# A change to a kernel

A Trainium2 kernel in Tile for eight cores. Each change is traced through the code before it is run; then its result is given, and at the end why.

## The inputs

From the reference program:

~~~python
kernel_name = 'mk_pixart_resid_d1_seqx_r2_bda9a6'
~~~

The reference program's inputs, by name, type and shape, before any split over the cores:

~~~text
x: bfloat16 [4, 1024, 512]
cond_1024: bfloat16 [4, 512]
ctx_1024: bfloat16 [4, 1024, 512]
L0_xcond_q_mu: bfloat16 [1, 1, 512]
L0_xcond_q_logsig: bfloat16 [1, 1, 512]
L0_xcond_lnkv_g: bfloat16 [512]
L0_xcond_lnkv_b: bfloat16 [512]
L0_xcond_lnq_g: bfloat16 [512]
L0_xcond_lnq_b: bfloat16 [512]
L0_xcond_lnm_g: bfloat16 [512]
L0_xcond_lnm_b: bfloat16 [512]
L0_xcond_lnp_g: bfloat16 [512]
L0_xcond_lnp_b: bfloat16 [512]
L0_xcond_wk: bfloat16 [512, 512]
L0_xcond_bk: bfloat16 [512]
L0_xcond_wv: bfloat16 [512, 512]
L0_xcond_bv: bfloat16 [512]
L0_xcond_wq: bfloat16 [512, 512]
L0_xcond_bq: bfloat16 [512]
L0_xcond_wu: bfloat16 [512, 512]
L0_xcond_bu: bfloat16 [512]
L0_xcond_w1: bfloat16 [512, 512]
L0_xcond_b1: bfloat16 [512]
L0_xcond_w2: bfloat16 [512, 512]
L0_xcond_b2: bfloat16 [512]
L0_ffn_w_router: bfloat16 [512]
L0_ffn_W_qkv: bfloat16 [1536, 512]
L0_ffn_W_out: bfloat16 [512, 512]
L0_ffn_g1: bfloat16 [512]
L0_ffn_g2: bfloat16 [512]
L0_ffn_W1: bfloat16 [1365, 512]
L0_ffn_W2: bfloat16 [1365, 512]
L0_ffn_W3: bfloat16 [512, 1365]
~~~

## The kernel

This version passes the check below. Parts that the changes do not touch are left out, as marked.

~~~python
import numpy as np
import ml_dtypes
from concourse import mybir, bass
from concourse.libnrt import TRN2_NUM_CORES_PER_NODE, PhysicalAddress, get_dma_mask_from_physical, logical_to_physical_core_id
from concourse.kernels.custom_comms.operand import DstId, remote_transfer
F32 = mybir.dt.float32
BF = mybir.dt.bfloat16
F16 = mybir.dt.float16
U32 = mybir.dt.uint32
A = mybir.AluOpType
AF = mybir.ActivationFunctionType
AX = mybir.AxisListType.X
# ... lines 13 to 15 left out
SC = float(np.float32(512.0 ** 0.5))
E_LOG = float(14 * np.log(2.0))
VS = float(2.0 ** 14)
EPS_A = 1e-8
# ... lines 20 to 31 left out
def _tables():
    p = np.arange(128)
    cols = []
    tie = []
    for r in range(8):
# ... lines 37 to 39 left out
        for kb in range(4):
            row = b * 1024 + h * 512 + kb * 128 + p
            t[:, 1 + 2 * kb] = row // 64
            t[:, 2 + 2 * kb] = row % 64
        t[0, 9] = 1.0
        t[:, 272:280] = p[:, None] + 128 * np.arange(8)[None, :]
        t[1, 10] = 1.0
# ... lines 47 to 57 stand in the diff
    for arm in tc.SwitchCoreId([mybir.EngineType.Pool], n=NODE):
        lg = arm.logical
        r = lg % 8
        taken = 0
        tr = []
        for src, dst, tgt, n, sem in plan(r):
            pd = logical_to_physical_core_id(lg - r + tgt, arm.node_id_4, trn_type="TRN2")
            free = get_dma_mask_from_physical(arm.pa.phys, pd) & ~taken
            mine = [e for e in range(16) if free >> e & 1][:n]
            assert len(mine) == n
            m = sum(1 << e for e in mine)
            taken |= m
            pa = PhysicalAddress.from_phys(pd)
            tr.append(remote_transfer(dst_ids=[DstId(rid=pa.rid, pnc=pa.pnc)], dma_engine_mask=m,
                                      remote_sem=sem.sem, src=src, dst=dst))
        cc.remote_dma_fused(tr)
        if after is not None and r == 0:
            after()
def kernel(tc, ins, outs):
    nc = tc.nc
    out = outs[0]
    V, S, G, PE = nc.vector, nc.scalar, nc.gpsimd, nc.tensor
    X = {k.replace("L0_xcond_", "").replace("L0_ffn_", "f_"): v for k, v in ins.items()}
    groups = [list(range(8))]
    tcols, ttie = _tables()
    tab = nc.inline_tensor(tcols, name="core_cols")
# ... lines 84 to 95 stand in the diff
        bp = pbm.__enter__()
        pam = tc.sbuf_pool(name="phasea", bufs=1)
        ap = pam.__enter__()
        def C(shape, dt, name):
            return cp.tile(shape, dt, name=name)
        def CA(shape, dt, name):
            return ap.tile(shape, dt, name=name)
        def CB(shape, dt, name):
            return bp.tile(shape, dt, name=name)
        def pa(name="pa"):
# ... lines 106 to 178 stand in the diff
        V.memset(ones16[:], 1.0)
        ones2 = C([2, 128], F16, "ones2")
        V.memset(ones2[:], 1.0)
        onesf = C([128, 128], F32, "onesf")
        V.memset(onesf[:], 1.0)
        id16 = C([128, 128], F16, "id16")
        V.tensor_copy(id16[:], idf[:])
        idb = C([128, 128], BF, "idb")
        V.tensor_copy(idb[:], idf[:])
        PT = psT.tile([128, 2, 4, 128], F16, name="PT")
        ptn = [0]
        def rstd(ve, name):
            rs = sp.tile([128, 1], F32, name="rs" + name, tag="rs")
            G.tensor_tensor(rs[:], ve, mhalf[:, 0:1], op=A.pow)
            return rs
        def bn_ln(src, name):
            st = sp.tile([128, 6], F32, name="st" + name, tag="st")
            V.bn_stats(st[:], src)
            mv = sp.tile([128, 2], F32, name="mv" + name, tag="mv")
            V.bn_aggr(mv[:], st[:])
            ve = sp.tile([128, 1], F32, name="ve" + name, tag="ve")
            V.tensor_scalar(ve[:], mv[:, 1:2], LN_EPS, None, op0=A.add)
            return mv[:, 0:1], rstd(ve[:], name)
        def sq_ln(src, ssum, name, want_var=False):
            nm = sp.tile([128, 2], F32, name="nm" + name, tag="nm")
            V.tensor_scalar(nm[:, 0:1], ssum, -1.0 / 512, None, op0=A.mult)
            ss = sp.tile([128, 1], F32, name="ssq" + name, tag="ssq")
            jk = wp.tile([128, 512], BF, name="jk", tag="jk")
            S.activation(jk[:], src, AF.Square, bias=nm[:, 0:1], accum_out=ss[:])
            ve = sp.tile([128, 1], F32, name="ve" + name, tag="ve")
            V.tensor_scalar(ve[:], ss[:], 1.0 / 512, LN_EPS, op0=A.mult, op1=A.add)
            return nm[:, 0:1], rstd(ve[:], name), ss
        def transpose_to(src16, dst_ap, name, eng):
            k = ptn[0]
            ptn[0] = 1 - k
            for c in range(4):
                PE.transpose(PT[:, k, c, :], src16[:, c * 128:(c + 1) * 128], id16[:])
            if eng == "v":
                V.tensor_copy(dst_ap, PT[:, k])
            else:
                S.copy(dst_ap, PT[:, k])
        zT = [CB([128, 4, 256], F16, "zT%d" % g) for g in range(2)]
        slots = [CB([128, 512], F32, "slots%d" % kb) for kb in range(4)]
        def make_z(kb, ssum, eng):
            nm, rs, _ = sq_ln(slots[kb][:], ssum, "z")
            z = wp.tile([128, 512], F16, name="z", tag="z")
# ... lines 225 to 230 stand in the diff
        colv = C([128, 32], F32, "colv")
        V.tensor_copy(colv[:, 0:nr], pcol[:, 0:nr])
        colb = C([128, 32], BF, "colb")
        V.tensor_copy(colb[:, 0:nr], pcol[:, 0:nr])
        col = {n: colv[:, 4 * i:4 * i + 4] for i, n in enumerate(names)}
        cbf = {n: colb[:, 4 * i:4 * i + 4] for i, n in enumerate(names)}
        M16 = CA([128, 4, 512], F16, "M16")
        N16 = ap.tile([128, 4, 512], F16, name="N16", tag="wkT")
        def fold(dst, lT, r):
            for i in range(4):
                p = pa("fold")
                for c in range(4):
# ... lines 243 to 267 stand in the diff
                PE.matmul(pbk[:, j:j + 1], lhsT=wqT[:, c, j * 128:(j + 1) * 128], rhs=cbf["bk"][:, c:c + 1], start=c == 0, stop=c == 3)
        bK = C([128, 4], F32, "bK")
        V.tensor_copy(bK[:], pbk[:, 0:4])
        KT = CB([128, 4, 1024], F16, "KT")
        Vp = CB([128, 8, 512], F16, "Vp")
# ... lines 273 to 277 left out
                V.tensor_scalar(KT[:, j, q * 512:(q + 1) * 512], p[:], bK[:, j:j + 1], col["lnq_g"][:, j:j + 1], op0=A.add, op1=A.mult)
        els = wp.tile([128, 512], F32, name="els", tag="t")
        S.activation(els[:], q_ls[:], AF.Exp)
        def slot_init(kb):
            mu, rs = bn_ln(xb[:, kb, :], "x")
            t = wp.tile([128, 512], F32, name="t", tag="s1")
            V.scalar_tensor_tensor(t[:], xb[:, kb, :], mu, els[:], op0=A.subtract, op1=A.mult)
            ssum = sp.tile([128, 1], F32, name="ssum", tag="ssum")
            V.scalar_tensor_tensor(slots[kb][:], t[:], rs[:], q_mu[:], op0=A.mult, op1=A.add, accum_out=ssum[:])
            make_z(kb, ssum[:], "s")
        kproj(0)
        slot_init(0)
        slot_init(1)
# ... lines 291 to 296 stand in the diff
            V.tensor_copy(h[:], src)
            l = wp.tile([2, 512], F32, name=name + "_l", tag="s2")
            V.tensor_tensor(l[:], src, h[:], op=A.subtract)
            V.tensor_scalar(l[:], l[:], tcl[0:2, 10:11], None, op0=A.mult)
            V.scalar_tensor_tensor(dst, h[:], tcl[0:2, 9:10], l[:], op0=A.mult, op1=A.add)
        bv2 = CA([128, 4, 2], BF, "bv2")
        V.tensor_copy(bv2[:], cbf["bv"].rearrange("p (c o) -> p c o", o=1).broadcast_to([128, 4, 2]))
# ... lines 304 to 310 left out
        def vproj(nb):
            p = pa("pv")
            for c in range(4):
                PE.matmul(p[:], lhsT=xinT[:, c, nb * 128:(nb + 1) * 128], rhs=N16[:, c, :], start=c == 0, stop=False)
            PE.matmul(p[:], lhsT=ones2[:], rhs=bV[:], start=False, stop=True)
            if nb % 2:
# ... lines 317 to 323 stand in the diff
                PE.matmul(ps2[0:2, :], lhsT=ones16[:], rhs=Vp[:, nb, :], start=nb == 0, stop=nb == 7)
# ... lines 325 to 336 stand in the diff
        pb = psD.tile([128, 8], F32, name="pb", tag="dn")
        for f in range(4):
# ... lines 339 to 346 stand in the diff
                PE.transpose(p12[:, 4 * w_ + c, 0:85], tlA[:, w_, c * 128:(c + 1) * 128], idb[0:85, 0:85])
        V.tensor_copy(w1T[:, :, 1280:1365], p12[:, 0:4, 0:85])
        V.tensor_copy(w2T[:, :, 1280:1365], p12[:, 4:8, 0:85])
# ... lines 350 to 490 stand in the diff
            pcm = tc.sbuf_pool(name="ffnp", bufs=1, side="right")
            fp = pcm.__enter__()
# ... lines 493 to 499 stand in the diff
            g2_r = bc("g2", row("f_g2"))
            hsnd = C([128, 4, 256], F16, "hsnd")
            rsnd = C([128, 1040], F16, "rsnd")
            h16 = C([128, 4, 512], F16, "h16")
            rw16 = C([128, 4, 1024], F16, "rw16")
            bo = C([128, 4, 512], BF, "bo")
            late = []
            for kb in range(4):
                x2 = fq.tile([128, 512], F32, name="x2", tag="x2", bufs=4)
# ... lines 509 to 520 stand in the diff
                V.tensor_tensor(r2[:], rs[:], rs[:], op=A.mult)
                ms = sp.tile([128, 1], F32, name="ms", tag="ms")
                V.scalar_tensor_tensor(ms[:], ss[:], 1.0 / 512, r2[:], op0=A.mult, op1=A.mult)
                ve = sp.tile([128, 1], F32, name="ve1", tag="ve")
                V.tensor_scalar(ve[:], ms[:], RMS_EPS, None, op0=A.add)
# ... lines 526 to 538 stand in the diff
                for kb in range(4):
# ... lines 540 to 549 stand in the diff
            for kb in range(4):
                V.tensor_scalar(P[:, kb, :], tcl[:, 16:272], rk[:, kb:kb + 1], None, op0=A.is_equal)
            hown = C([128, 4, 256], F16, "hown")
            for c2_ in range(2):
                ph = pa("ph")
                for ci in range(2):
                    c = 2 * c2_ + ci
                    for kb in range(4):
                        PE.matmul(ph[:, ci * 256:(ci + 1) * 256], lhsT=h16[:, kb, c * 128:(c + 1) * 128], rhs=P[:, kb, :], start=kb == 0, stop=kb == 3)
                v = ph[:].rearrange("p (c k) -> p c k", c=2)
                cs = slice(2 * c2_, 2 * c2_ + 2)
# ... lines 561 to 567 stand in the diff
                pi = psD.tile([128, 8], F32, name="pi", tag="dn")
                for kb in range(4):
                    PE.matmul(pi[:, 0:2], lhsT=P[:, kb, oth * 128:(oth + 1) * 128], rhs=gid[:, kb, :], start=kb == 0, stop=kb == 3)
                for hf in range(2):
                    pw = pa("pw")
                    for kb in range(4):
                        PE.matmul(pw[:], lhsT=P[:, kb, oth * 128:(oth + 1) * 128], rhs=rw16[:, kb, hf * 512:(hf + 1) * 512], start=kb == 0, stop=kb == 3)
                    if oth:
                        S.copy(rsnd[:, hf * 512:(hf + 1) * 512], pw[:])
                    else:
                        V.tensor_copy(xown[:, hf * 512:(hf + 1) * 512], pw[:])
                if oth:
                    V.tensor_copy(rsnd[:, 1024:1026], pi[:, 0:2])
# ... lines 581 to 588 stand in the diff
            V.tensor_tensor(hT[:], hown[:], hrcv[:], op=A.add)
            QT = C([128, 4, 128], F16, "QT")
            KT2 = C([128, 4, 256], F16, "KT2")
            V2 = C([128, 2, 512], F16, "V2")
            pq = pa("pq")
# ... lines 594 to 614 left out
            for hp_ in range(8):
                j, o = hp_ // 2, (hp_ % 2)
                h0 = 4 * j + 2 * o
# ... lines 618 to 624 stand in the diff
                    pscs.append(psc)
                V.tensor_scalar(nmx[:, h0:h0 + 2], mx[:, h0:h0 + 2], -aT, None, op0=A.mult)
                pe_ = fp.tile([128, 2, 256], F16, name="pexp", tag="pexp", bufs=2)
                for i in range(2):
                    S.activation(pe_[:, i, :], pscs[i][:, 0:256], AF.Exp, bias=nmx[:, h0 + i:h0 + i + 1], scale=aT, accum_out=sm[:, h0 + i:h0 + i + 1])
                k = ptn[0]
                ptn[0] = 1 - k
# ... lines 632 to 645 left out
            gix = C([128, 1], F32, "gix")
# ... lines 647 to 660 left out
            jk = wp.tile([128, 512], BF, name="jk", tag="jk")
# ... lines 662 to 672 left out
            for fb in range(3):
# ... lines 674 to 681 left out
                for a_, b_, n in segs:
                    sl = slice(a_ * 128, b_ * 128)
                    th = wp.tile([128, 512], F32, name="th", tag="t")
                    S.activation(th[0:n, sl], pu[0:n, sl], AF.Tanh, scale=0.5)
                    t2 = wp.tile([128, 512], F32, name="t2", tag="s2")
                    V.scalar_tensor_tensor(t2[0:n, sl], th[0:n, sl], 1.0, pu[0:n, sl], op0=A.add, op1=A.mult)
                    V.tensor_tensor(gT[0:n, 4 * fb + a_:4 * fb + b_, :].rearrange("p f k -> p (f k)"), t2[0:n, sl], pv[0:n, sl], op=A.mult)
            p3o = pa("p3o")
            for f in range(11):
                n = min(128, 1365 - f * 128)
# ... lines 692 to 702 stand in the diff
        of = out.rearrange("b n d -> (b n) d")
        for r in range(8):
# ... lines 705 to 707 stand in the diff
~~~

## The check

Each version is built for the chip and then run in the instruction-level simulator with its race detector on. The run must end, and the outputs must be finite and agree with the reference within bounds. A version can fail by a data race, a semaphore race, a deadlock, NaN or inf, wrong values, a read of memory that it has not written, or a refusal by the build. The simulator fills memory that was never written with NaN and refuses most reads of bytes that still belong to an earlier tile. Tile gives a tile its slot at its first write; tiles of one tag take their slots in the order in which the code first writes them, while other ready work may be reordered; a deadlock over slots is found when the kernel is built.

## Change 1, to the kernel above

~~~diff
--- before.py
+++ after.py
@@ -47,11 +47,11 @@
         t[:, 16:144] = 128 * h + np.arange(128)[None, :]
         t[:, 144:272] = 128 * (1 - h) + np.arange(128)[None, :]
         cols.append(t)
-        q = np.zeros((128, 4, 1024), np.float32)
+        q = np.zeros((128, 5, 512), np.float32)
         for kb in range(4):
             i = kb * 128 + p
-            q[:, kb, :512] = np.where(np.arange(512)[None, :] < i[:, None], -1e-30, 0.0)
-            q[:, kb, 512:] = -1e-30 if h == 1 else 0.0
+            q[:, kb, :] = np.where(np.arange(512)[None, :] < i[:, None], -1e-30, 0.0)
+        q[:, 4] = -1e-30 if h == 1 else 0.0
         tie.append(q)
     return np.stack(cols), np.stack(tie)
 def p2p(tc, cc, plan, after=None):
@@ -84,12 +84,12 @@
     tabt = nc.inline_tensor(ttie.astype(ml_dtypes.bfloat16), name="core_tie")
     ident = nc.inline_tensor(np.eye(128, dtype=np.float32), name="ident_f32")
     trin = nc.inline_tensor(np.where(np.arange(128)[None, :] <= np.arange(128)[:, None], 0.0, NEG).astype(ml_dtypes.bfloat16), name="tri_bf16")
+    zeros = nc.inline_tensor(np.zeros((1, 7 * 2048), ml_dtypes.bfloat16), name="zeros")
     pid = nc.sync.partition_id()
     with tc.sbuf_pool(name="const", bufs=1) as cp, \
          tc.sbuf_pool(name="work", bufs=2) as wp, \
          tc.sbuf_pool(name="small", bufs=4) as sp, \
-         tc.psum_pool(name="psL", bufs=2) as psL, \
-         tc.psum_pool(name="psA", bufs=4) as psA, \
+         tc.psum_pool(name="psA", bufs=6) as psA, \
          tc.psum_pool(name="psT", bufs=1) as psT, \
          tc.psum_pool(name="psD", bufs=1) as psD:
         pbm = tc.sbuf_pool(name="iterp", bufs=1, side="right")
@@ -106,73 +106,64 @@
             return psA.tile([128, 512], F32, name=name, tag="pa")
         def row(n):
             return X[n].rearrange("(o d) -> o d", o=1)
+        cur = [C]
+        def bc(name, src, pool=None):
+            t = (pool or cur[0])([128, 512], BF, "bc_" + name)
+            nc.sync.dma_start(out=t[:], in_=src.broadcast_to([128, 512]))
+            return t
         cb = CA([128, 8, 512], BF, "cb")
-        ctxv = X["ctx_1024"].rearrange("a (k p) d -> p (a k) d", p=128)
-        for q in range(4):
-            nc.scalar.dma_start(out=cb[:, 2 * q:2 * q + 2, :], in_=ctxv[:, 2 * q:2 * q + 2, :])
         wkT = ap.tile([128, 4, 512], BF, name="wkT", tag="wkT")
         wqT = CA([128, 4, 512], BF, "wqT")
         wvT = CA([128, 4, 512], BF, "wvT")
+        wu = CA([128, 4, 512], BF, "wu")
+        xb = C([128, 4, 512], BF, "xb")
         idf = C([128, 128], F32, "idf")
-        nc.sync.dma_start(out=idf[:], in_=ident[:, :])
-        nc.sync.dma_start_transpose(out=wkT[:], in_=X["wk"][:, :])
-        nc.sync.dma_start_transpose(out=wqT[:], in_=X["wq"][:, :])
-        nc.sync.dma_start_transpose(out=wvT[:], in_=X["wv"][:, :])
-        xb = C([128, 4, 512], BF, "xb")
-        nc.scalar.dma_start(out=xb[:], in_=X["x"].rearrange("a (k p) d -> p (a k) d", p=128))
-        wu = CA([128, 4, 512], BF, "wu")
-        nc.scalar.dma_start(out=wu[:], in_=X["wu"].rearrange("(c p) j -> p c j", p=128))
         tcl = C([128, 280], F32, "tcl")
-        nc.scalar.dma_start(out=tcl[:], in_=tab[bass.ds(nc.scalar.partition_id(), 1), :, :].rearrange("o p c -> p (o c)"))
         rows = CA([32, 128], BF, "rows")
-        names = ["lnkv_g", "lnkv_b", "bk", "bv", "lnq_g", "lnm_b", "b1"]
-        for i, n in enumerate(names):
-            nc.gpsimd.dma_start(out=rows[4 * i:4 * i + 4, :], in_=X[n].rearrange("(c p) -> c p", p=128))
-        cur = [C]
-        def bc(name, src, pool=None):
-            t = (pool or cur[0])([128, 512], BF, "bc_" + name)
-            nc.scalar.dma_start(out=t[:], in_=src.broadcast_to([128, 512]))
-            return t
-        q_ls = bc("qls", X["q_logsig"].rearrange("a b d -> (a b) d"), CA)
-        q_mu = bc("qmu", X["q_mu"].rearrange("a b d -> (a b) d"), CA)
+        w1 = CB([128, 4, 512], BF, "w1")
+        w2 = CB([128, 4, 512], BF, "w2")
         bu2 = CA([2, 512], BF, "bu2")
-        nc.scalar.dma_start(out=bu2[:], in_=row("bu").broadcast_to([2, 512]))
         sq_ = C([128, 4, 192], BF, "sq_")
         so_ = C([128, 4, 64], BF, "so_")
         s1_ = C([128, 4, 160], BF, "s1_")
         s2_ = C([128, 4, 160], BF, "s2_")
         s3_ = C([128, 10, 64], BF, "s3_")
+        tlA = wp.tile([85, 2, 512], BF, name="tlA", tag="s2")
+        t3in = CA([64, 85], BF, "t3in")
+        mask = C([128, 256], BF, "mask")
+        ctxv = X["ctx_1024"].rearrange("a (k p) d -> p (a k) d", p=128)
+        for q in range(4):
+            nc.scalar.dma_start(out=cb[:, 2 * q:2 * q + 2, :], in_=ctxv[:, 2 * q:2 * q + 2, :])
+        nc.sync.dma_start(out=idf[:], in_=ident[:, :])
+        nc.sync.dma_start_transpose(out=wkT[:], in_=X["wk"][:, :])
+        names = ["lnkv_g", "lnkv_b", "bk", "bv", "lnq_g", "lnm_b", "b1"]
+        for i, n in enumerate(names):
+            nc.sync.dma_start(out=rows[4 * i:4 * i + 4, :], in_=X[n].rearrange("(c p) -> c p", p=128))
+        nc.sync.dma_start_transpose(out=wqT[:], in_=X["wq"][:, :])
+        nc.sync.dma_start(out=xb[:], in_=X["x"].rearrange("a (k p) d -> p (a k) d", p=128))
+        q_ls = bc("qls", X["q_logsig"].rearrange("a b d -> (a b) d"), CA)
+        q_mu = bc("qmu", X["q_mu"].rearrange("a b d -> (a b) d"), CA)
+        nc.sync.dma_start(out=tcl[:], in_=tab[bass.ds(pid, 1), :, :].rearrange("o p c -> p (o c)"))
+        nc.sync.dma_start_transpose(out=wvT[:], in_=X["wv"][:, :])
+        nc.sync.dma_start(out=wu[:], in_=X["wu"].rearrange("(c p) j -> p c j", p=128))
+        nc.sync.dma_start(out=bu2[:], in_=row("bu").broadcast_to([2, 512]))
         nc.sync.dma_start_transpose(out=sq_[:], in_=X["f_W_qkv"][:, :])
         nc.sync.dma_start_transpose(out=so_[:], in_=X["f_W_out"][:, :])
         nc.sync.dma_start_transpose(out=s3_[:], in_=X["f_W3"][:, 0:1280])
         nc.sync.dma_start_transpose(out=s1_[:], in_=X["f_W1"][bass.ds(pid * 160, 160), :])
         nc.sync.dma_start_transpose(out=s2_[:], in_=X["f_W2"][bass.ds(pid * 160, 160), :])
-        w1 = CB([128, 4, 512], BF, "w1")
-        nc.scalar.dma_start(out=w1[:], in_=X["w1"].rearrange("(c p) j -> p c j", p=128))
-        w2 = CB([128, 4, 512], BF, "w2")
-        nc.scalar.dma_start(out=w2[:], in_=X["w2"].rearrange("(c p) j -> p c j", p=128))
+        nc.sync.dma_start(out=w1[:], in_=X["w1"].rearrange("(c p) j -> p c j", p=128))
+        nc.sync.dma_start(out=w2[:], in_=X["w2"].rearrange("(c p) j -> p c j", p=128))
         b2_r = bc("b2", row("b2"), lambda s_, d_, n_: wp.tile(s_, d_, name=n_, tag="jk"))
         cd_r = bc("cond", X["cond_1024"][:, :], lambda s_, d_, n_: wp.tile(s_, d_, name=n_, tag="jk"))
-        c2 = CB([128, 512], F32, "c2")
-        G.tensor_tensor(c2[:], b2_r[:], cd_r[:], op=A.add)
         gm_r = bc("gm", row("lnm_g"))
         lg_r = bc("lnpg", row("lnp_g"))
         lb_r = bc("lnpb", row("lnp_b"))
-        tlA = wp.tile([85, 2, 512], BF, name="tlA", tag="s2")
-        nc.scalar.dma_start(out=tlA[:, 0, :], in_=X["f_W1"][1280:1365, :])
-        nc.scalar.dma_start(out=tlA[:, 1, :], in_=X["f_W2"][1280:1365, :])
-        t3in = CA([64, 85], BF, "t3in")
-        nc.scalar.dma_start(out=t3in[:], in_=X["f_W3"][:, 1280:1365])
-        mask = C([128, 256], BF, "mask")
-        nc.scalar.dma_start(out=mask[:, 0:128], in_=trin[:, :])
-        gat = C([128, 7, 4, 512], BF, "gat")
-        fin = C([128, 8, 512], BF, "fin")
+        nc.sync.dma_start(out=tlA[:, 0, :], in_=X["f_W1"][1280:1365, :])
+        nc.sync.dma_start(out=tlA[:, 1, :], in_=X["f_W2"][1280:1365, :])
+        nc.sync.dma_start(out=t3in[:], in_=X["f_W3"][:, 1280:1365])
+        nc.sync.dma_start(out=mask[:, 0:128], in_=trin[:, :])
         fidx = C([128, 8], F32, "fidx")
-        gv = gat[:].rearrange("p a b c -> p a (b c)").bitcast(F32)
-        for k in range(7):
-            (G if k < 4 else V).memset(gv[:, k], 0.0)
-        V.memset(fin[:].rearrange("p a b -> p (a b)").bitcast(F32), 0.0)
-        V.tensor_copy(fidx[:], tcl[:, 272:280])
         mhalf = C([128, 8], F32, "mhalf")
         V.memset(mhalf[:], -0.5)
         ones16 = C([128, 2], F16, "ones16")
@@ -225,6 +216,8 @@
             V.tensor_scalar(z[:], slots[kb][:], nm, rs[:], op0=A.add, op1=A.mult)
             g, kl = kb // 2, kb % 2
             transpose_to(z, zT[g][:, :, kl * 128:(kl + 1) * 128], "z", eng)
+        warm = sp.tile([128, 1], F32, name="warm", tag="warm")
+        S.activation(warm[:], mhalf[:, 0:1], AF.Exp)
         pcol = psD.tile([128, 32], BF, name="pcol", tag="dn")
         nr = 4 * len(names)
         PE.transpose(pcol[:, 0:nr], rows[0:nr, :], idb[0:nr, 0:nr])
@@ -243,25 +236,26 @@
                     PE.matmul(p[:], lhsT=lT[:, c, i * 128:(i + 1) * 128], rhs=r[:, c, :], start=c == 0, stop=c == 3)
                 S.copy(dst[:, i, :], p[:])
         xinT = CA([128, 4, 1024], F16, "xinT")
-        def ctx_ln(nb):
-            mu, rs = bn_ln(cb[:, nb, :], "c")
-            xz = wp.tile([128, 512], F16, name="xz", tag="z1")
-            V.tensor_scalar(xz[:], cb[:, nb, :], mu, rs[:], op0=A.subtract, op1=A.mult)
-            k = ptn[0]
-            ptn[0] = 1 - k
+        def ctx_ln(pr):
+            xp = psA.tile([128, 4, 2, 128], F16, name="xp", tag="pa")
+            for i in range(2):
+                nb = 2 * pr + i
+                mu, rs = bn_ln(cb[:, nb, :], "c")
+                xz = wp.tile([128, 512], F16, name="xz", tag="z1")
+                V.tensor_scalar(xz[:], cb[:, nb, :], mu, rs[:], op0=A.subtract, op1=A.mult)
+                for c in range(4):
+                    PE.transpose(xp[:, c, i, :], xz[:, c * 128:(c + 1) * 128], id16[:])
             for c in range(4):
-                PE.transpose(PT[:, k, c, :], xz[:, c * 128:(c + 1) * 128], id16[:])
-            for c in range(4):
-                d = xinT[:, c, nb * 128:(nb + 1) * 128]
+                d = xinT[:, c, pr * 256:(pr + 1) * 256].rearrange("p (i t) -> p i t", i=2)
                 if c % 2:
-                    V.tensor_scalar(d, PT[:, k, c, :], col["lnkv_g"][:, c:c + 1], col["lnkv_b"][:, c:c + 1], op0=A.mult, op1=A.add)
+                    V.tensor_scalar(d, xp[:, c], col["lnkv_g"][:, c:c + 1], col["lnkv_b"][:, c:c + 1], op0=A.mult, op1=A.add)
                 else:
-                    S.activation(d, PT[:, k, c, :], AF.Identity, scale=col["lnkv_g"][:, c:c + 1], bias=col["lnkv_b"][:, c:c + 1])
-        for nb in range(4):
-            ctx_ln(nb)
+                    S.activation(d, xp[:, c], AF.Identity, scale=col["lnkv_g"][:, c:c + 1], bias=col["lnkv_b"][:, c:c + 1])
+        for pr in range(2):
+            ctx_ln(pr)
         fold(M16, wkT, wqT)
-        for nb in range(4, 8):
-            ctx_ln(nb)
+        for pr in range(2, 4):
+            ctx_ln(pr)
         pbk = psD.tile([128, 8], F32, name="pbk", tag="dn")
         for j in range(4):
             for c in range(4):
@@ -291,6 +285,134 @@
         kproj(1)
         slot_init(2)
         slot_init(3)
+        SX = [[C([128, 2, 2, 2, 4], F32, "SX%d%d" % (it, q)) for q in range(2)] for it in range(3)]
+        scx = C([128, 2, 4], F32, "scx")
+        hrcv = C([128, 4, 256], F16, "hrcv")
+        rrcv = C([128, 1040], F16, "rrcv")
+        dum = C([128, 2], F32, "dum")
+        V.memset(dum[:], 0.0)
+        E = [CB([128, 8, 256], F16, "E%d" % g) for g in range(2)]
+        z1T = [CB([128, 4, 256], F16, "z1T%d" % g) for g in range(2)]
+        geT = [CB([128, 4, 256], F16, "geT%d" % g) for g in range(2)]
+        epsV = C([2, 512], F16, "epsV")
+        b1f = C([128, 4], F32, "b1f")
+        c2 = CB([128, 512], F32, "c2")
+        t3s = C([85, 64], BF, "t3s")
+        def pair(cc, src, dst, n, k):
+            p2p(tc, cc, lambda r: [(src, dst, r ^ 1, n, cc.sems[k])])
+            cc.wait_inc(cc.sems[k], n, acquire=[dst])
+        def logits(it, g, pr):
+            L = psA.tile([128, 2, 256], F32, name="L", tag="pa")
+            for i in range(2):
+                nb = 2 * pr + i
+                for c in range(4):
+                    PE.matmul(L[:, i, :], lhsT=KT[:, c, nb * 128:(nb + 1) * 128], rhs=zT[g][:, c, :], start=c == 0, stop=c == 3)
+            q, o = pr // 2, 2 * (pr % 2)
+            sx = SX[it][q]
+            V.tensor_reduce(sx[:, 0, g, 0, o:o + 2], L[:], axis=AX, op=A.max)
+            nb_ = sp.tile([128, 2], F32, name="nbias", tag="nbias")
+            V.tensor_scalar(nb_[:], sx[:, 0, g, 0, o:o + 2], -SC, E_LOG, op0=A.mult, op1=A.add)
+            for i in range(2):
+                S.activation(E[g][:, 2 * pr + i, :], L[:, i, :], AF.Exp, bias=nb_[:, i:i + 1], scale=SC, accum_out=sx[:, 0, g, 1, o + i:o + i + 1])
+        def weights(it, q):
+            sx = SX[it][q]
+            m_all = sx[:, :, :, 0, :].rearrange("p a g n -> p (a g) n")
+            s_all = sx[:, :, :, 1, :].rearrange("p a g n -> p (a g) n")
+            M = sp.tile([128, 4], F32, name="M", tag="M")
+            V.tensor_reduce(M[:], sx[:, :, :, 0, :].rearrange("p a g n -> p n (a g)"), axis=AX, op=A.max)
+            d = sp.tile([128, 4, 4], F32, name="d", tag="d")
+            V.tensor_tensor(d[:], m_all, M[:].rearrange("p (o n) -> p o n", o=1).broadcast_to([128, 4, 4]), op=A.subtract)
+            e = sp.tile([128, 4, 4], F32, name="e", tag="e")
+            S.activation(e[:], d[:], AF.Exp, scale=SC)
+            es = sp.tile([128, 4, 4], F32, name="es", tag="es")
+            V.tensor_tensor(es[:], e[:], s_all, op=A.mult)
+            ss = sp.tile([128, 4], F32, name="ss", tag="ss")
+            V.tensor_reduce(ss[:], es[:].rearrange("p s n -> p n s"), axis=AX, op=A.add)
+            rs = sp.tile([128, 4], F32, name="rS", tag="rS")
+            V.reciprocal(rs[:], ss[:])
+            w = sp.tile([128, 2, 4], F32, name="w", tag="w")
+            V.scalar_tensor_tensor(w[:], e[:, 0:2, :], VS, rs[:].rearrange("p (o n) -> p o n", o=1).broadcast_to([128, 2, 4]), op0=A.mult, op1=A.mult)
+            for g in range(2):
+                for i in range(4):
+                    nb = 4 * q + i
+                    V.tensor_scalar(E[g][:, nb, :], E[g][:, nb, :], w[:, g, i:i + 1], None, op0=A.mult)
+        def upd(g, dn):
+            us = [pa("u") for _ in range(2)]
+            for q in range(2):
+                for kl in range(2):
+                    kb = 2 * g + kl
+                    for i in range(4):
+                        nb = 4 * q + i
+                        lh = E[g][:, nb, kl * 128:(kl + 1) * 128]
+                        PE.matmul(us[kl][:], lhsT=lh, rhs=Vp[:, nb, :], start=nb == 0, stop=False)
+                        PE.matmul(dn[:, 2 * kb + q:2 * kb + q + 1], lhsT=lh, rhs=ones16[:, 0:1], start=i == 0, stop=i == 3)
+            for kl in range(2):
+                PE.matmul(us[kl][:], lhsT=ones2[:], rhs=epsV[:], start=False, stop=True)
+            return us
+        def mlp_in(g, us, dn):
+            s1ps = []
+            for kl in range(2):
+                kb = 2 * g + kl
+                dd = sp.tile([128, 1], F32, name="dd", tag="dd")
+                V.tensor_scalar(dd[:], dn[:, 2 * kb:2 * kb + 1], 1024 * EPS_A * VS, None, op0=A.add)
+                dd2 = sp.tile([128, 1], F32, name="dd2", tag="dd2")
+                V.tensor_tensor(dd2[:], dd[:], dn[:, 2 * kb + 1:2 * kb + 2], op=A.add)
+                rd = sp.tile([128, 1], F32, name="rd", tag="rd")
+                V.reciprocal(rd[:], dd2[:])
+                s1 = wp.tile([128, 512], F32, name="s1", tag="s1")
+                ssum = sp.tile([128, 1], F32, name="ssum", tag="ssum")
+                V.scalar_tensor_tensor(s1[:], us[kl][:], rd[:], slots[kb][:], op0=A.mult, op1=A.add, accum_out=ssum[:])
+                nm, rs, _ = sq_ln(s1[:], ssum[:], "s1")
+                tz = wp.tile([128, 512], F32, name="tz", tag="t")
+                V.scalar_tensor_tensor(tz[:], s1[:], nm, gm_r[:], op0=A.add, op1=A.mult)
+                z1 = wp.tile([128, 512], F16, name="z1", tag="z1")
+                V.tensor_scalar(z1[:], tz[:], rs[:], None, op0=A.mult)
+                s1p = bp.tile([128, 512], F32, name="s1p", tag="s1p%d" % kb, bufs=1)
+                G.tensor_tensor(s1p[:], s1[:], c2[:], op=A.add)
+                s1ps.append(s1p)
+                transpose_to(z1, z1T[g][:, :, kl * 128:(kl + 1) * 128], "z1", "s")
+            return s1ps
+        def mlp(it, g, s1ps):
+            for f2 in range(2):
+                hp = psA.tile([128, 2, 256], F32, name="hp", tag="pa")
+                for i in range(2):
+                    f = 2 * f2 + i
+                    for c in range(4):
+                        PE.matmul(hp[:, i, :], lhsT=w1[:, c, f * 128:(f + 1) * 128], rhs=z1T[g][:, c, :], start=c == 0, stop=c == 3)
+                    S.activation(geT[g][:, f, :], hp[:, i, :], AF.Gelu, bias=b1f[:, f:f + 1])
+            for kl in range(2):
+                kb = 2 * g + kl
+                wo = pa("wo")
+                for f in range(4):
+                    PE.matmul(wo[:], lhsT=geT[g][:, f, kl * 128:(kl + 1) * 128], rhs=w2[:, f, :], start=f == 0, stop=f == 3)
+                s2 = wp.tile([128, 512], F32, name="s2", tag="s2")
+                ssum = sp.tile([128, 1], F32, name="ssum", tag="ssum")
+                V.scalar_tensor_tensor(s2[:], wo[:], 1.0, s1ps[kl][:], op0=A.mult, op1=A.add, accum_out=ssum[:])
+                nm, rs, _ = sq_ln(s2[:], ssum[:], "s2")
+                t = wp.tile([128, 512], F32, name="t", tag="t")
+                V.scalar_tensor_tensor(t[:], s2[:], nm, lg_r[:], op0=A.add, op1=A.mult)
+                ssum2 = sp.tile([128, 1], F32, name="ssum2", tag="ssum2")
+                V.scalar_tensor_tensor(slots[kb][:], t[:], rs[:], lb_r[:], op0=A.mult, op1=A.add, accum_out=ssum2[:])
+                if it < 2:
+                    make_z(kb, ssum2[:], "s")
+        def soft(it, cc, base):
+            for pr in range(4):
+                logits(it, 0, pr)
+            for q in range(2):
+                logits(it, 1, 2 * q)
+                logits(it, 1, 2 * q + 1)
+                pair(cc, SX[it][q][:, 0], SX[it][q][:, 1], 4, base + q)
+                weights(it, q)
+        def update(it):
+            dn = psD.tile([128, 8], F32, name="dn", tag="dn")
+            u0 = upd(0, dn)
+            a0 = mlp_in(0, u0, dn)
+            u1 = upd(1, dn)
+            a1 = mlp_in(1, u1, dn)
+            mlp(it, 0, a0)
+            mlp(it, 1, a1)
+        with tc.collective(replica_groups=groups, shared_outs=[t[:] for t in SX[0]], sems=2, alternate_barrier_sems=True) as cc:
+            soft(0, cc, 0)
         fold(N16, wvT, wu)
         def hilo(dst, src, name):
             h = wp.tile([2, 512], F16, name=name + "_h", tag="z")
@@ -317,7 +439,6 @@
                 V.tensor_copy(Vp[:, nb, :], p[:])
             else:
                 S.copy(Vp[:, nb, :], p[:])
-        epsV = C([2, 512], F16, "epsV")
         def eps_rows():
             ps2 = pa("ps2")
             for nb in range(8):
@@ -325,12 +446,6 @@
             ev = wp.tile([2, 512], F32, name="ev", tag="t")
             V.tensor_scalar(ev[:], ps2[0:2, :], VS * EPS_A, None, op0=A.mult)
             hilo(epsV[:], ev[:], "evr")
-        b1f = C([128, 4], F32, "b1f")
-        qkvT = C([128, 4, 1536], BF, "qkvT")
-        woT = C([128, 4, 512], BF, "woT")
-        w1T = C([128, 4, 1376], BF, "w1T")
-        w2T = C([128, 4, 1376], BF, "w2T")
-        w3T = C([128, 11, 512], BF, "w3T")
         for nb in range(8):
             vproj(nb)
         eps_rows()
@@ -339,8 +454,18 @@
             for c in range(4):
                 PE.matmul(pb[:, f:f + 1], lhsT=w1[:, c, f * 128:(f + 1) * 128], rhs=cbf["lnm_b"][:, c:c + 1], start=c == 0, stop=c == 3)
         V.tensor_tensor(b1f[:], pb[:, 0:4], col["b1"], op=A.add)
+        G.tensor_tensor(c2[:], b2_r[:], cd_r[:], op=A.add)
+        pam.__exit__(None, None, None)
+        pgm = tc.sbuf_pool(name="gatp", bufs=1)
+        gp = pgm.__enter__()
+        qkvT = gp.tile([128, 4, 1536], BF, name="qkvT")
+        woT = gp.tile([128, 4, 512], BF, name="woT")
+        w1T = gp.tile([128, 4, 1376], BF, name="w1T")
+        w2T = gp.tile([128, 4, 1376], BF, name="w2T")
+        w3T = gp.tile([128, 11, 512], BF, name="w3T")
+        gat = gp.tile([128, 7, 4, 512], BF, name="gat")
+        fin = gp.tile([128, 8, 512], BF, name="fin")
         V.tensor_scalar(mask[:, 128:256], onesf[:], tcl[:, 0:1], None, op0=A.mult)
-        t3s = C([85, 64], BF, "t3s")
         p12 = psD.tile([128, 8, 88], BF, name="p12", tag="dn")
         for w_ in range(2):
             for c in range(4):
@@ -350,141 +475,20 @@
         p3 = psD.tile([128, 64], BF, name="p3", tag="dn")
         PE.transpose(p3[0:85, :], t3in[:], idb[0:64, 0:64])
         V.tensor_copy(t3s[:], p3[0:85, :])
-        pam.__exit__(None, None, None)
-        pem = tc.sbuf_pool(name="ep", bufs=1)
-        ep = pem.__enter__()
-        SX = [[C([128, 2, 2, 2, 4], F32, "SX%d%d" % (it, q)) for q in range(2)] for it in range(3)]
-        scx = C([128, 2, 4], F32, "scx")
-        hrcv = C([128, 4, 256], F16, "hrcv")
-        rrcv = C([128, 1040], F16, "rrcv")
-        dum = C([128, 2], F32, "dum")
-        V.memset(dum[:], 0.0)
+        nc.sync.dma_start(out=gat[:].rearrange("p a b c -> p (a b c)"), in_=zeros[:, :].broadcast_to([128, 7 * 2048]))
+        nc.sync.dma_start(out=fin[:].rearrange("p a b -> p (a b)"), in_=zeros[:, 0:4096].broadcast_to([128, 4096]))
+        V.tensor_copy(fidx[:], tcl[:, 272:280])
+        update(0)
         ffw = [(qkvT[:], sq_[:]), (woT[:], so_[:]), (w3T[:, 0:10, :], s3_[:]), (w1T[:, :, 0:1280], s1_[:]), (w2T[:, :, 0:1280], s2_[:]),
                (w3T[0:85, 10:11, :], t3s[:].rearrange("p (c i) -> p c i", c=1))]
-        shared = [t[:] for a in SX for t in a] + [t[:] for t in (scx, hrcv, rrcv, gat, fin, fidx, dum, qkvT, woT, w1T, w2T, w3T)]
-        E = [ep.tile([128, 8, 256], F16, name="E%d" % g) for g in range(2)]
-        z1T = [ep.tile([128, 4, 256], F16, name="z1T%d" % g) for g in range(2)]
-        geT = [ep.tile([128, 4, 256], F16, name="geT%d" % g) for g in range(2)]
-        fsum = [0]
-        with tc.collective(replica_groups=groups, shared_outs=shared, sems=12) as cc:
-            def pair(src, dst, n, k):
-                p2p(tc, cc, lambda r: [(src, dst, r ^ 1, n, cc.sems[k])])
-                cc.wait_inc(cc.sems[k], n, acquire=[dst])
-            def ffw_send(ks):
-                for k in ks:
-                    fsum[0] += cc.remote_dma_broadcast_einops(ffw[k][0], ffw[k][1], remote_sem=cc.sems[11], repeat="R p c i -> S p c (R i)")
-            for it in range(3):
-                def logits(g, pr):
-                    L = psL.tile([128, 2, 256], F32, name="L", tag="L")
-                    for i in range(2):
-                        nb = 2 * pr + i
-                        for c in range(4):
-                            PE.matmul(L[:, i, :], lhsT=KT[:, c, nb * 128:(nb + 1) * 128], rhs=zT[g][:, c, :], start=c == 0, stop=c == 3)
-                    q, o = pr // 2, 2 * (pr % 2)
-                    sx = SX[it][q]
-                    V.tensor_reduce(sx[:, 0, g, 0, o:o + 2], L[:], axis=AX, op=A.max)
-                    nb_ = sp.tile([128, 2], F32, name="nbias", tag="nbias")
-                    V.tensor_scalar(nb_[:], sx[:, 0, g, 0, o:o + 2], -SC, E_LOG, op0=A.mult, op1=A.add)
-                    for i in range(2):
-                        S.activation(E[g][:, 2 * pr + i, :], L[:, i, :], AF.Exp, bias=nb_[:, i:i + 1], scale=SC, accum_out=sx[:, 0, g, 1, o + i:o + i + 1])
-                def weights(q):
-                    sx = SX[it][q]
-                    m_all = sx[:, :, :, 0, :].rearrange("p a g n -> p (a g) n")
-                    s_all = sx[:, :, :, 1, :].rearrange("p a g n -> p (a g) n")
-                    M = sp.tile([128, 4], F32, name="M", tag="M")
-                    V.tensor_reduce(M[:], sx[:, :, :, 0, :].rearrange("p a g n -> p n (a g)"), axis=AX, op=A.max)
-                    d = sp.tile([128, 4, 4], F32, name="d", tag="d")
-                    V.tensor_tensor(d[:], m_all, M[:].rearrange("p (o n) -> p o n", o=1).broadcast_to([128, 4, 4]), op=A.subtract)
-                    e = sp.tile([128, 4, 4], F32, name="e", tag="e")
-                    S.activation(e[:], d[:], AF.Exp, scale=SC)
-                    es = sp.tile([128, 4, 4], F32, name="es", tag="es")
-                    V.tensor_tensor(es[:], e[:], s_all, op=A.mult)
-                    ss = sp.tile([128, 4], F32, name="ss", tag="ss")
-                    V.tensor_reduce(ss[:], es[:].rearrange("p s n -> p n s"), axis=AX, op=A.add)
-                    rs = sp.tile([128, 4], F32, name="rS", tag="rS")
-                    V.reciprocal(rs[:], ss[:])
-                    w = sp.tile([128, 2, 4], F32, name="w", tag="w")
-                    V.scalar_tensor_tensor(w[:], e[:, 0:2, :], VS, rs[:].rearrange("p (o n) -> p o n", o=1).broadcast_to([128, 2, 4]), op0=A.mult, op1=A.mult)
-                    for g in range(2):
-                        for i in range(4):
-                            nb = 4 * q + i
-                            V.tensor_scalar(E[g][:, nb, :], E[g][:, nb, :], w[:, g, i:i + 1], None, op0=A.mult)
-                for pr in range(4):
-                    logits(0, pr)
-                for q in range(2):
-                    logits(1, 2 * q)
-                    logits(1, 2 * q + 1)
-                    pair(SX[it][q][:, 0], SX[it][q][:, 1], 4, 2 * it + q)
-                    weights(q)
-                if it == 0:
-                    ffw_send([0, 1, 2, 5, 3, 4])
-                dn = psD.tile([128, 8], F32, name="dn", tag="dn")
-                def upd(g):
-                    us = [pa("u") for _ in range(2)]
-                    for q in range(2):
-                        for kl in range(2):
-                            kb = 2 * g + kl
-                            for i in range(4):
-                                nb = 4 * q + i
-                                lh = E[g][:, nb, kl * 128:(kl + 1) * 128]
-                                PE.matmul(us[kl][:], lhsT=lh, rhs=Vp[:, nb, :], start=nb == 0, stop=False)
-                                PE.matmul(dn[:, 2 * kb + q:2 * kb + q + 1], lhsT=lh, rhs=ones16[:, 0:1], start=i == 0, stop=i == 3)
-                    for kl in range(2):
-                        PE.matmul(us[kl][:], lhsT=ones2[:], rhs=epsV[:], start=False, stop=True)
-                    return us
-                def mlp_in(g, us):
-                    s1ps = []
-                    for kl in range(2):
-                        kb = 2 * g + kl
-                        dd = sp.tile([128, 1], F32, name="dd", tag="dd")
-                        V.tensor_scalar(dd[:], dn[:, 2 * kb:2 * kb + 1], 1024 * EPS_A * VS, None, op0=A.add)
-                        dd2 = sp.tile([128, 1], F32, name="dd2", tag="dd2")
-                        V.tensor_tensor(dd2[:], dd[:], dn[:, 2 * kb + 1:2 * kb + 2], op=A.add)
-                        rd = sp.tile([128, 1], F32, name="rd", tag="rd")
-                        V.reciprocal(rd[:], dd2[:])
-                        s1 = wp.tile([128, 512], F32, name="s1", tag="s1")
-                        ssum = sp.tile([128, 1], F32, name="ssum", tag="ssum")
-                        V.scalar_tensor_tensor(s1[:], us[kl][:], rd[:], slots[kb][:], op0=A.mult, op1=A.add, accum_out=ssum[:])
-                        nm, rs, _ = sq_ln(s1[:], ssum[:], "s1")
-                        tz = wp.tile([128, 512], F32, name="tz", tag="t")
-                        V.scalar_tensor_tensor(tz[:], s1[:], nm, gm_r[:], op0=A.add, op1=A.mult)
-                        z1 = wp.tile([128, 512], F16, name="z1", tag="z1")
-                        V.tensor_scalar(z1[:], tz[:], rs[:], None, op0=A.mult)
-                        s1p = ep.tile([128, 512], F32, name="s1p", tag="s1p%d" % kb, bufs=1)
-                        G.tensor_tensor(s1p[:], s1[:], c2[:], op=A.add)
-                        s1ps.append(s1p)
-                        transpose_to(z1, z1T[g][:, :, kl * 128:(kl + 1) * 128], "z1", "s")
-                    return s1ps
-                def mlp(g, s1ps):
-                    for f2 in range(2):
-                        hp = psL.tile([128, 2, 256], F32, name="hp", tag="L")
-                        for i in range(2):
-                            f = 2 * f2 + i
-                            for c in range(4):
-                                PE.matmul(hp[:, i, :], lhsT=w1[:, c, f * 128:(f + 1) * 128], rhs=z1T[g][:, c, :], start=c == 0, stop=c == 3)
-                            S.activation(geT[g][:, f, :], hp[:, i, :], AF.Gelu, bias=b1f[:, f:f + 1])
-                    for kl in range(2):
-                        kb = 2 * g + kl
-                        wo = pa("wo")
-                        for f in range(4):
-                            PE.matmul(wo[:], lhsT=geT[g][:, f, kl * 128:(kl + 1) * 128], rhs=w2[:, f, :], start=f == 0, stop=f == 3)
-                        s2 = wp.tile([128, 512], F32, name="s2", tag="s2")
-                        ssum = sp.tile([128, 1], F32, name="ssum", tag="ssum")
-                        V.scalar_tensor_tensor(s2[:], wo[:], 1.0, s1ps[kl][:], op0=A.mult, op1=A.add, accum_out=ssum[:])
-                        nm, rs, _ = sq_ln(s2[:], ssum[:], "s2")
-                        t = wp.tile([128, 512], F32, name="t", tag="t")
-                        V.scalar_tensor_tensor(t[:], s2[:], nm, lg_r[:], op0=A.add, op1=A.mult)
-                        ssum2 = sp.tile([128, 1], F32, name="ssum2", tag="ssum2")
-                        V.scalar_tensor_tensor(slots[kb][:], t[:], rs[:], lb_r[:], op0=A.mult, op1=A.add, accum_out=ssum2[:])
-                        if it < 2:
-                            make_z(kb, ssum2[:], "s")
-                u0 = upd(0)
-                a0 = mlp_in(0, u0)
-                u1 = upd(1)
-                a1 = mlp_in(1, u1)
-                mlp(0, a0)
-                mlp(1, a1)
-            pem.__exit__(None, None, None)
+        shared = [t[:] for a in SX[1:] for t in a] + [t[:] for t in (scx, hrcv, rrcv, gat, fin, fidx, dum, qkvT, woT, w1T, w2T, w3T)]
+        with tc.collective(replica_groups=groups, shared_outs=shared, sems=10, alternate_barrier_sems=True) as cc:
+            fsum = 0
+            for k in (0, 1, 2, 5, 3, 4):
+                fsum += cc.remote_dma_broadcast_einops(ffw[k][0], ffw[k][1], remote_sem=cc.sems[9], repeat="R p c i -> S p c (R i)")
+            for it in range(1, 3):
+                soft(it, cc, 2 * it - 2)
+                update(it)
             fpm = tc.sbuf_pool(name="ffnq", bufs=1)
             fq = fpm.__enter__()
             pbm.__exit__(None, None, None)
@@ -493,7 +497,7 @@
             def C(shape, dt, name):
                 return fp.tile(shape, dt, name=name)
             cur[0] = C
-            tie = fq.tile([128, 4, 1024], BF, name="tie")
+            tie = fq.tile([128, 5, 512], BF, name="tie")
             nc.sync.dma_start(out=tie[:], in_=tabt[bass.ds(pid, 1), :, :, :].rearrange("o p k c -> p (o k) c"))
             wr_r = bc("wr", row("f_w_router"))
             g1_r = bc("g1", row("f_g1"))
@@ -509,12 +513,12 @@
                 ssum = sp.tile([128, 1], F32, name="ssum", tag="ssum")
                 V.scalar_tensor_tensor(x2[:], slots[kb][:], 1.0, xb[:, kb, :], op0=A.mult, op1=A.add, accum_out=ssum[:])
                 nm, rs, ss = sq_ln(x2[:], ssum[:], "x2")
-                xl = fq.tile([128, 512], F32, name="xl", tag="xl", bufs=4)
+                xl = fp.tile([128, 512], F32, name="xl", tag="xl", bufs=4)
                 V.tensor_scalar(xl[:], x2[:], nm, rs[:], op0=A.add, op1=A.mult)
                 junk = wp.tile([128, 512], F32, name="junk", tag="t")
                 V.scalar_tensor_tensor(junk[:], xl[:], 1.0, wr_r[:], op0=A.mult, op1=A.mult, accum_out=scx[:, 0, kb:kb + 1])
                 late.append((x2, xl, rs, ss))
-            pair(scx[:, 0], scx[:, 1], 4, 6)
+            pair(cc, scx[:, 0], scx[:, 1], 4, 4)
             for kb in range(4):
                 x2, xl, rs, ss = late[kb]
                 r2 = sp.tile([128, 1], F32, name="r2", tag="r2")
@@ -526,13 +530,14 @@
                 r1 = rstd(ve[:], "r1")
                 V.scalar_tensor_tensor(h16[:, kb, :], xl[:], r1[:], g1_r[:], op0=A.mult, op1=A.mult)
                 S.copy(rw16[:, kb, 0:512], xl[:])
+            for kb in range(4):
+                x2, xl, rs, ss = late[kb]
                 base = x2
                 G.tensor_tensor(base[:], x2[:], xl[:], op=A.add)
                 S.copy(rw16[:, kb, 512:1024], base[:])
                 S.copy(bo[:, kb, :], base[:])
             gid = C([128, 4, 2], F16, "gid")
             V.tensor_copy(gid[:], tcl[:, 1:9].rearrange("p (k a) -> p k a", a=2))
-            srow = C([128, 1024], F32, "srow")
             rkh = C([128, 2, 4], F32, "rkh")
             for hh in range(2):
                 pr_ = pa("prow")
@@ -540,10 +545,9 @@
                     dg = fp.tile([128, 128], F32, name="dg", tag="dg", bufs=2)
                     V.tensor_scalar(dg[:], idf[:], scx[:, hh, kb:kb + 1], None, op0=A.mult)
                     PE.matmul(pr_[:, kb * 128:(kb + 1) * 128], lhsT=onesf[:], rhs=dg[:], start=True, stop=True)
-                S.copy(srow[:, hh * 512:(hh + 1) * 512], pr_[:])
                 for kb in range(4):
-                    junk = fp.tile([128, 512], BF, name="junk2", tag="junk2", bufs=2)
-                    V.scalar_tensor_tensor(junk[:], srow[:, hh * 512:(hh + 1) * 512], scx[:, 0, kb:kb + 1], tie[:, kb, hh * 512:(hh + 1) * 512], op0=A.subtract, op1=A.is_gt, accum_out=rkh[:, hh, kb:kb + 1])
+                    junk = wp.tile([128, 512], BF, name="junk2", tag="jk")
+                    V.scalar_tensor_tensor(junk[:], pr_[:], scx[:, 0, kb:kb + 1], tie[:, 4 if hh else kb, :], op0=A.subtract, op1=A.is_gt, accum_out=rkh[:, hh, kb:kb + 1])
             rk = C([128, 4], F32, "rk")
             V.tensor_tensor(rk[:], rkh[:, 0, :], rkh[:, 1, :], op=A.add)
             P = C([128, 4, 256], F16, "P")
@@ -561,7 +565,7 @@
                 S.copy(hsnd[:, cs, 128:256], v[:, :, 0:128])
                 V.tensor_copy(hsnd[:, cs, 0:128], v[:, :, 128:256])
                 V.tensor_copy(hown[:, cs, :], v)
-            pair(hsnd[:], hrcv[:], 16, 8)
+            pair(cc, hsnd[:], hrcv[:], 16, 5)
             xown = C([128, 1024], F32, "xown")
             iown = C([128, 2], F32, "iown")
             for oth in (1, 0):
@@ -581,8 +585,8 @@
                     V.memset(rsnd[:, 1026:1040], 0.0)
                 else:
                     V.tensor_copy(iown[:], pi[:, 0:2])
-            pair(rsnd[:], rrcv[:], 16, 9)
-            cc.wait_inc(cc.sems[11], fsum[0], acquire=[t[:] for t in (qkvT, woT, w1T, w2T, w3T)])
+            pair(cc, rsnd[:], rrcv[:], 16, 6)
+            cc.wait_inc(cc.sems[9], fsum, acquire=[t[:] for t in (qkvT, woT, w1T, w2T, w3T)])
             p2p(tc, cc, lambda r: [(bo[:], gat[:, r - 1], 0, 8, cc.sems[7])] if r else [(gid[:, 0, :], dum[:].bitcast(F16)[:, 0:2], 0, 8, cc.sems[7])],
                 after=lambda: cc.wait_inc(cc.sems[7], 64, acquire=[gat[:], dum[:]]))
             hT = C([128, 4, 256], F16, "hT")
@@ -618,7 +622,7 @@
                 pscs = []
                 for i in range(2):
                     hh = 2 * o + i
-                    psc = psL.tile([128, 512], F32, name="psc", tag="L") if o == 0 else pa("psc")
+                    psc = pa("psc")
                     PE.matmul(psc[:, 0:256], lhsT=idb[:], rhs=mask[:], start=True, stop=False)
                     PE.matmul(psc[:, 0:256], lhsT=QT[32 * hh:32 * hh + 32, j, :], rhs=KT2[32 * hh:32 * hh + 32, j, :], start=False, stop=True)
                     V.tensor_reduce(mx[:, h0 + i:h0 + i + 1], psc[:, 0:256], axis=AX, op=A.max)
@@ -692,11 +696,11 @@
                 PE.matmul(p3o[:], lhsT=gT[0:n, f, :], rhs=w3T[0:n, f, :], start=f == 0, stop=f == 10)
             fo = wp.tile([128, 512], BF, name="fo", tag="jk")
             V.scalar_tensor_tensor(fo[:], p3o[:], 0.5, ba, op0=A.mult, op1=A.add)
-            p2p(tc, cc, lambda r: [(gix[:], fidx[:, r:r + 1], 0, 4, cc.sems[10]), (fo[:], fin[:, r], 0, 4, cc.sems[10])],
-                after=lambda: cc.wait_inc(cc.sems[10], 64, acquire=[fin[:], fidx[:]]))
+            p2p(tc, cc, lambda r: [(gix[:], fidx[:, r:r + 1], 0, 4, cc.sems[8]), (fo[:], fin[:, r], 0, 4, cc.sems[8])],
+                after=lambda: cc.wait_inc(cc.sems[8], 64, acquire=[fin[:], fidx[:]]))
         for r in range(8):
             b, h = r // 2, r % 2
-            (nc.sync if r % 2 else nc.scalar).dma_start(
+            nc.sync.dma_start(
                 out=out[b, h * 512:(h + 1) * 512, :].rearrange("(k p) d -> p k d", p=128), in_=gat[:, r - 1] if r else bo[:])
         fiu = C([128, 8], U32, "fiu")
         V.tensor_copy(fiu[:], fidx[:])
@@ -705,3 +709,4 @@
             G.indirect_dma_start(out=of, out_offset=bass.IndirectOffsetOnAxis(ap=fiu[:, r:r + 1], axis=0), in_=fin[:, r, :], in_offset=None)
         pcm.__exit__(None, None, None)
         fpm.__exit__(None, None, None)
+        pgm.__exit__(None, None, None)
~~~

### Trace

1. The hunks, in order.
 - `_tables`: `q` goes from (128, 4, 1024) to (128, 5, 512), and row 4 takes the cross-half constant.
 - Pools: `zeros` is added; `psL` goes and `psA` gets `bufs=6`.
 - Loads are reordered onto sync. The first `c2` add, the memsets of `gat` and `fin`, and their `C` tiles go.
 - `warm` is added. `ctx_ln` works on pairs in an F16 `xp` tile of tag `pa`.
 - `SX`, `E`, `z1T`, `geT` and the loop functions move up. A first collective (`sems=2`) runs `soft(0, cc, 0)` before `vproj`.
 - The `c2` add now follows `b1f`; then `pam.__exit__`, pool `gatp`, the `p12`/`p3` work, the zero DMAs and `update(0)`.
 - The second collective has `sems=10`, with renumbered semaphores.
 - Router: `tie` has 5 rows, `xl` is in `fp`, `srow` goes, and `junk2` is in tag `jk`. `psc` is always `pa`. The output DMAs go on sync, and `pgm` exits last.

2. PSUM. `PT` takes 2·4·128·2 = 2048 B, one bank. `psA` 6 + `psT` 1 + `psD` 1 = 8 banks, all of PSUM as the Trainium skill counts it. `xp` is 4·2·128·2 = 2048 B and `L` is 2·256·4 = 2048 B, one bank each. In `update`, `u0` and `u1` hold up to four and `hp`/`wo` rotate through the rest. This fits.

3. Semaphores. In the first collective, `base + q` gives 0 and 1 of 2. In the second, `2 * it - 2` gives 0, 1 for it=1 and 2, 3 for it=2; then 4, 5, 6, 7 and 8, with 9 for the weights. All ten are distinct. Each `pair` waits for the count `n` that it sends (4 or 16). The index-7 wait is 8 sources × 8 = 64, and the index-8 wait is 8 × (4+4) = 64. No two waits of one collective share a semaphore.

4. Router. Old column `hh * 512` at row `kb` becomes row `kb` for hh=0 and row 4 for hh=1. The old upper half was the same constant for every `kb`, so the values match. `junk2` reads `pr_` (PSUM), a pointer scalar and `tie` (SBUF): one PSUM tensor input, which VectorE allows. `xl` is read only inside the life of `fp`.

5. Zero fill. `zeros` has 7·2048 = 14336 columns, and `gat` is 7·4·512 = 14336 per partition; `fin` is 8·512 = 4096. Both are written before the second collective lists them. `SX[0]` is listed in the first collective, and its peer half is read after `cc.wait_inc(..., acquire=[dst])`. No unwritten read appears.

6. `ctx_ln`. For pr=3, `nb` is 6 and 7 and the columns are 768..1023. `xp[:, c]` is (128, 2, 128) and `d` is rearranged the same way. The PSUM output is F16 by transpose, which writes the input's dtype. This closes.

7. Tag `jk` of `wp`, two slots. `b2_r` and `cd_r` take both by DMA. The next first write is `sq_ln`'s `jk` in `make_z`, called from `slot_init(0)`; it needs one of them released. Their only reader is `G.tensor_tensor(c2[:], b2_r[:], cd_r[:], op=A.add)`. That stood right after the loads; now it follows `soft(0, cc, 0)`, `vproj` and `b1f`. Can it run early? Its data depend only on the two DMAs, and `c2` has its own slot in `bp`, so the scheduler may pull ready work forward. But the collective lies between, with `for arm in tc.SwitchCoreId([mybir.EngineType.Pool], n=NODE)` in every `p2p`. The add is a Pool instruction too. The switch sends `SX`, which depends on `zT`, which depends on `make_z`, which needs the `jk` slot. If an instruction after a switch on Pool cannot be placed before it, the cycle is closed: jk slot → c2 add → switch → SX → zT → jk slot. The printed lines give no other reader that would release the slot.

8. Tag `s2`: `tlA` holds one slot until the `p12` transposes, and the two `hilo` calls use the other in turn. `soft` writes no `s2` tile, and `mlp` first writes one in `update(0)`, after `tlA`'s last read. This one closes.

9. `phasea` now exits before the `p12`/`p3` work. Which tiles of `ap` are read after it? `tlA` is in `wp`; `mask`, `onesf`, `tcl` and `idb` are in `cp`. But `t3in = CA([64, 85], BF, "t3in")` is in `ap`, and `PE.transpose(p3[0:85, :], t3in[:], idb[0:64, 0:64])` stands after `pam.__exit__` and after `gatp` is opened over the same side of SBUF.

10. What follows from that read? A tile is released after all its accessors, so `t3in`'s release waits for the `p3` transpose. `p3` and `p12` share tag `dn` of `psD`, one slot, so `p3` waits until `p12` has been read by `V.tensor_copy(w1T[:, :, 1280:1365], ...)` and the `w2T` copy. Those are first writes of `gatp` tiles, needing space that `phasea` gives up.

11. Does that space include `t3in`? By load order, `cb` 8192, `wkT` 4096, `rows` 256, `wqT` 4096, `q_ls` and `q_mu` 2048, `wvT` 4096, `wu` 4096 and `bu2` 1024 put it near byte 27904. Placed by declaration, `qkvT` 12288 + `woT` 4096 + `w1T` 11008 = 27392, so `w2T` covers it. Placed by first write, `w1T` and `w2T` end at 22016 and miss it. In the first case, or if the region is handed over whole, the wait is circular: w2T → t3in release → p3 → p12 release → w2T. In the second, `gat` waits for `p3` normally.

12. Weighing. The arithmetic, semaphores and banks hold. Two slot waits are suspect: `jk` held across the collective by the moved `c2` add, and `t3in` read after its pool closed, behind a single `dn` slot. Either ends as a wait on itself found by the build. A read of `t3in` after its bytes are reassigned is the lesser alternative. Both could escape if the scheduler hoists the add and places `w2T` clear of `t3in`. The forecast is a deadlock over slots, with real room for a pass.

Verdict before the run: it deadlocks (chance of passing: 33 in 100).

### Result

The version deadlocked.

~~~text
concourse.bass_interp.DeadlockException: Deadlock detected!
Tile p3_1150 (needed by I-1151, InstMatmult from kernel.py::476) is waiting for a slot of tag 'dn' of pool 'psD' (bufs=1); all of that tag's slots are held by p12_1139.
If the tiles on a line above must be live at the same time, raise bufs= for their tag or give some of them another tag.
Core 0, ins I-1127, BassTilePoolBoundary (release boundary of pool phasea) from kernel.py::458 deadlocked waiting for instruction I-1151, InstMatmult from kernel.py::476 to complete in instruction I-1127
Core 0, ins I-1128, BassTilePoolBoundary (alloc boundary of pool gatp) from kernel.py::460 deadlocked waiting for instruction I-1127, BassTilePoolBoundary (release boundary of pool phasea) from kernel.py::458 to complete in instruction I-1128
Core 0, ins I-1148, InstTensorCopy from kernel.py::473 deadlocked waiting for instruction I-1128, BassTilePoolBoundary (alloc boundary of pool gatp) from kernel.py::460 to complete in instruction I-1148
Core 0, ins I-1149, InstTensorCopy from kernel.py::474 deadlocked waiting for instruction I-1128, BassTilePoolBoundary (alloc boundary of pool gatp) from kernel.py::460 to complete in instruction I-1149
Core 0, ins I-1149, InstTensorCopy from kernel.py::474 deadlocked waiting for instruction I-1148, InstTensorCopy from kernel.py::473 to start in instruction I-1149
Core 0, ins I-1152, InstTensorCopy from kernel.py::477 deadlocked waiting for instruction I-1151, InstMatmult from kernel.py::476 to complete in instruction I-1152
Core 0, ins I-1153, InstDMACopy from kernel.py::478 deadlocked waiting for instruction I-1128, BassTilePoolBoundary (alloc boundary of pool gatp) from kernel.py::460 to complete in instruction I-1153
Core 0, ins I-1154, InstDMACopy from kernel.py::479 deadlocked waiting for instruction I-1128, BassTilePoolBoundary (alloc boundary of pool gatp) from kernel.py::460 to complete in instruction I-1154
Core 0, ins I-1160, InstMatmult from kernel.py::348 deadlocked waitin
~~~

## Trying a fix

Steps 9 to 11 found it: `t3in` keeps `phasea` open (I-1127) until I-1151. `p3_1150` waits for `p12_1139`, whose release needs I-1148 and I-1149, blocked by `gatp`'s boundary I-1128. The moved exit caused it; transposing `t3in` before that exit suffices.

~~~diff
--- before.py
+++ after.py
@@ -456,4 +456,7 @@
         V.tensor_tensor(b1f[:], pb[:, 0:4], col["b1"], op=A.add)
         G.tensor_tensor(c2[:], b2_r[:], cd_r[:], op=A.add)
+        p3 = psD.tile([128, 64], BF, name="p3", tag="dn")
+        PE.transpose(p3[0:85, :], t3in[:], idb[0:64, 0:64])
+        V.tensor_copy(t3s[:], p3[0:85, :])
         pam.__exit__(None, None, None)
         pgm = tc.sbuf_pool(name="gatp", bufs=1)
@@ -473,7 +476,4 @@
         V.tensor_copy(w1T[:, :, 1280:1365], p12[:, 0:4, 0:85])
         V.tensor_copy(w2T[:, :, 1280:1365], p12[:, 4:8, 0:85])
-        p3 = psD.tile([128, 64], BF, name="p3", tag="dn")
-        PE.transpose(p3[0:85, :], t3in[:], idb[0:64, 0:64])
-        V.tensor_copy(t3s[:], p3[0:85, :])
         nc.sync.dma_start(out=gat[:].rearrange("p a b c -> p (a b c)"), in_=zeros[:, :].broadcast_to([128, 7 * 2048]))
         nc.sync.dma_start(out=fin[:].rearrange("p a b -> p (a b)"), in_=zeros[:, 0:4096].broadcast_to([128, 4096]))
~~~

`p3` now follows `pb` in `dn`, and its copy into `t3s` needs nothing of `gatp`. `phasea` can then close, and `p12` drains into the new pool. No bytes or banks are added. The message names no wait for `jk`, so the late `c2` add probably ran early enough. What remains is a fault hidden behind the stop: `xl` now lies in `fp`, which needs the last reads of `slots`, or a race in the second collective. Chance of passing: 77 in 100.

The patched version passed the check.

The run confirms that closing `phasea` after the `t3in` read ends the cycle, with the moved `c2` add and `xl` in `fp` left as they are; the patched version was not run on a chip. The patch cures the fault and keeps the change. It gives up only the place of `p3` after `p12`: `p12` now takes the `dn` slot second. A second `dn` slot would need a ninth PSUM bank.

## Why change 1 failed

The deciding rule comes from the message: a pool's release waits for the last user of any of its tiles, and by default the allocation of a new pool on the released pool's bytes waits for that whole release, wherever in the pool the tile's bytes lie. In the passing kernel `w1T` and `w2T` were `C` tiles in `const`, and `pam.__exit__` stood after the `p3` transpose and the `t3s` copy, so draining `p12` needed no space from `phasea`.

On a chip. The build stops while the instructions are being ordered, so no program exists and nothing reaches a chip.

The trace in hindsight. Steps 9 and 10 decided it and hold.

Step 11 is false where it says of placement by first write "In the second, `gat` waits for `p3` normally": its sums hold, but the message shows the copies waiting at a boundary of the whole pool, so a clear address gives no escape. Step 12's "places `w2T` clear of `t3in`" falls with it.

Step 7 left open whether the moved `c2` add closes a cycle on `jk`. The patched version keeps that add where the change put it and passes, so it was no fault. Step 12's alternative, a read of `t3in` after its bytes are reassigned, did not occur.

To carry over. When a pool's exit is moved earlier and a new pool opens there, look for every later reader of the old pool's tiles, and check whether such a reader waits, through its data or through a slot, for any write into the new pool.
